# A change to a kernel

A Trainium2 kernel in raw Bass. Each change is traced through the code before it is run; then its result is given, and at the end why.

## The inputs

From the reference program:

~~~python
kernel_name = 'mk_decoder_postln_d4_seqx_r8_32d529'
~~~

The reference program's inputs, by name, type and shape:

~~~text
x: float32 [4, 256, 128]
ctx_1024: float32 [4, 256, 128]
mask_Bx1xSxS2_ik1: int32 [4, 1, 256, 256]
L0_attn_A_log: float32 [128, 16]
L0_attn_W_xdt: float32 [64, 128]
L0_attn_b_xdt: float32 [64]
L0_attn_W_dt: float32 [128, 64]
L0_attn_b_dt: float32 [128]
L0_attn_W_B: float32 [16, 128]
L0_attn_b_B: float32 [16]
L0_attn_W_C: float32 [16, 128]
L0_attn_b_C: float32 [16]
L0_attn_D: float32 [128]
L0_xattn_Wq: float32 [128, 128]
L0_xattn_bq: float32 [128]
L0_xattn_Wk: float32 [128, 128]
L0_xattn_bk: float32 [128]
L0_xattn_Wv: float32 [128, 128]
L0_xattn_bv: float32 [128]
L0_xattn_Wo: float32 [128, 128]
L0_xattn_bo: float32 [128]
L0_ffn_qw: float32 [128, 128]
L0_ffn_qb: float32 [128]
L0_ffn_kw: float32 [128, 32]
L0_ffn_kb: float32 [32]
L0_ffn_vw: float32 [128, 32]
L0_ffn_vb: float32 [32]
L0_ffn_ow: float32 [128, 128]
L0_ffn_ob: float32 [128]
L0_ffn_gate_w: float32 [128, 8]
L0_ffn_w1: float32 [8, 128, 256]
L0_ffn_w2: float32 [8, 256, 128]
L0_ffn_norm1_w: float32 [128]
L0_ffn_norm2_w: float32 [128]
L1_attn_weight: float32 [2048, 128]
L1_xattn_w_q: float32 [128, 128]
L1_xattn_w_k: float32 [128, 128]
L1_xattn_w_v: float32 [128, 128]
L1_xattn_w_o: float32 [128, 128]
L1_ffn_Wg: float32 [128, 8]
L1_ffn_bg: float32 [8]
L1_ffn_W1: float32 [8, 128, 256]
L1_ffn_b1: float32 [8, 256]
L1_ffn_W2: float32 [8, 256, 128]
L1_ffn_b2: float32 [8, 128]
L2_attn_w_qkv: float32 [128, 384]
L2_attn_b_qkv: float32 [384]
L2_attn_w_out: float32 [128, 128]
L2_attn_b_out: float32 [128]
L2_xattn_adj: float32 [256, 256]
L2_xattn_Wq: float32 [128, 128]
L2_xattn_bq: float32 [128]
L2_xattn_Wk: float32 [128, 128]
L2_xattn_bk: float32 [128]
L2_xattn_Wv: float32 [128, 128]
L2_xattn_bv: float32 [128]
L2_xattn_Wo: float32 [128, 128]
L2_xattn_bo: float32 [128]
L2_ffn_gate_w: float32 [8, 128]
L2_ffn_w1: float32 [8, 512, 128]
L2_ffn_w2: float32 [8, 128, 512]
L2_ffn_w3: float32 [8, 512, 128]
L3_attn_Wq: float32 [128, 1024]
L3_attn_Wk: float32 [128, 1024]
L3_attn_Wv: float32 [128, 1024]
L3_attn_Wo: float32 [1024, 128]
L3_attn_Kq: float32 [16, 64, 64]
L3_attn_Kk: float32 [16, 64, 64]
L3_xattn_Wq: float32 [128, 128]
L3_xattn_Wkv: float32 [16, 128]
L3_xattn_Wc: float32 [128, 128]
L3_ffn_Wr: float32 [128, 8]
L3_ffn_br: float32 [8]
L3_ffn_W1: float32 [8, 128, 256]
L3_ffn_b1: float32 [8, 256]
L3_ffn_W2: float32 [8, 256, 128]
L3_ffn_b2: float32 [8, 128]
~~~

## The kernel

This version passes the check below. Parts that the changes do not touch are left out, as marked.

~~~python
from collections import deque
from contextlib import ExitStack
import concourse.bass as bass
from concourse import mybir
B, S, D = 4, 256, 128
NH, DH = 16, 8
NT = B * S
TPB = S // 128
NTT = NT // 128
NE = 8
SCALE = float(DH) ** -0.5
NEG = -1e30
CAPACITY = int(1.25 * NT * 2 / NE)
LN_EPS = 1e-5
RMS_EPS = 1e-6
NSTATE, DT_RANK = 16, 64
NSCAN = 3
DISPATCHED = 2
BY_PE = 2
NBLOCK, NGROUP, PER_GROUP = 15, 5, 3
HD, FD = 64, 64
PART_ROWS = ((slice(0, 3), slice(3, 6, 2), slice(4, 5)), (slice(0, 1), slice(1, 6, 4), slice(2, 5)))
ROWS_K = 6 * DH
SHIFT_ROW = ROWS_K
ROWS_ALL = ROWS_K + 2
NPAIR = NH // 2
HALF = NPAIR // 2
NBUF_P = 8
NBUF_L = 8
NFEAT = 5
NEARLY = 7
NROWS = 3
SLOT_HEAD = [s // 2 + NPAIR * (s % 2) for s in range(NH)]
VALUE_HEAD = [SLOT_HEAD[8 * r + 4 * half + j] for half in range(2) for r in range(2) for j in range(4)]
OUT_HEAD = [SLOT_HEAD[8 * r + 4 * half + j] for r in range(2) for j in range(4) for half in range(2)]
CROSS = (0, 3, 5)
BIASED = {0: 0, 1: 1, 4: 2, 5: 3}
SELF_WIDE = 2
CAUSAL = 4
MASKED = 5
GATHERED = 6
SUBLAYERS = [("mamba", 0), ("attn", 0), ("attn", 1), ("moe", 0), ("attn", 2), ("attn", 3), ("moe", 1),
             ("attn", 4), ("attn", 5), ("moe", 2), ("linear", 0), ("attn", 6), ("moe", 3)]
SUB_OF = {x: s for s, x in enumerate(SUBLAYERS)}
LAST = len(SUBLAYERS) - 1
RMS_SUBLAYERS = (2, 3)
MOE_F = (256, 256, 512, 256)
PE, ACT, DVE, POOL, SP = range(5)
COST = {
# ... lines 50 to 70 left out
LANDING = {"SC": 2.2, "BL": 2.5, "YS": 2.2, "YG": 2.2, "RL": 2.1, "ROWS": 4.2, "SHIFT": 3.2, "GB": 2.2, "GL": 2.5, "LD": 2.5, "LW": 4.0}
KB_PER_US = 400.0
KB = {"RH": 256, "RL": 512, "ROWS": 768, "SHIFT": 8, "GB": 8, "GL": 256, "BL": 192, "YS": 192, "LW": 1024,
      ("LD", "w"): 2048, ("LD", "part"): 2048, ("LD", "wide"): 1024, ("LD", "mask"): 1536, ("LD", "mask2"): 512, ("LD", "mask3"): 512, ("LD", "lin"): 2048,
      ("LD", "select"): 576, ("LD", "ctx"): 128, ("LD", "zero"): 1920}
HOP = 0.2
NARROW = ("LB", "SM", "P2", "MT", "MB", "MC")
TO_NARROW, TO_WIDE = 0.09, 0.04
PIPE = 0.2
FILL, FILL_OVER, FILL_ONE = 0.9, 0.3, 0.22
LOOK_BACK, ENOUGH = 3.4, 0.85
TABLE = {"P2": "exp", "LF": "exp", "DZ": "exp", "MX": "exp", "DL": "exp"}
TABLE_LOAD = 1.4
# ... lines 84 to 105 left out
def table(st):
    if st[0] == "MH":
        return ("gelu", "gelu", None, None)[st[1]]
    if st[0] == "DH":
        return "silu"
    if st[:2] == ("GATE", 1):
        return "exp"
    return TABLE.get(st[0])
def finish_steps(s, b):
    steps = [("STAT", s, b)]
    if SUBLAYERS[s] == ("moe", 0):
        steps.append(("STAT2", s, b))
    steps.append(("NORM", s, b))
    if s != LAST:
        steps.append(("XT", s, b))
    return steps
def weighing(a, b, g):
    return ("PV" if g % 2 else "PA", a, b, g // 2)
def expert_units(m):
    return [(e, f) for e in range(NE) for f in range(MOE_F[m] // 256)]
UNITS = [(0, 0), (0, 1), (0, 2), (0, 3), (1, 0), (1, 1), (1, 2), (1, 3),
# ... lines 127 to 129 left out
def attention_behind(s):
    return SUBLAYERS[s + 1][1] if s < LAST and SUBLAYERS[s + 1][0] == "attn" and SUBLAYERS[s + 1][1] in BIASED else None
# ... lines 132 to 147 left out
        chain = []
# ... lines 149 to 188 left out
    def x_of(s, b):
        return [("XT", s - 1, b)] if s else []
    def at(n):
        return UNITS[n]
    def narrow_before(n):
        n -= 1
        while n >= 0 and at(n)[0] == SELF_WIDE:
            n -= 1
        return [at(n)] if n >= 0 else []
    def out_read(n):
        if n < 0:
            return []
        return [("STAT", SUB_OF[("attn", SELF_WIDE)], at(n)[1])] if at(n)[0] == SELF_WIDE else [("OT", *at(n))]
    def routed_before(m, b, back):
        order = [(m, b) for m in range(4) for b in range(B) if m != DISPATCHED]
        i = order.index((m, b)) - back
        return order[i] if i >= 0 else None
    def unit_before(m, b, u, back):
        units = expert_units(m)
        i = b * len(units) + units.index(u) - back
        return (m, i // len(units), *units[i % len(units)]) if i >= 0 else None
# ... lines 210 to 283 left out
        before = routed_before(m, b, 2)
# ... lines 285 to 287 left out
        before = routed_before(m, b, 1)
# ... lines 289 to 352 left out
        before = ([("SM", MASKED, b - 1, NPAIR - 1)] if way == 0 else [("P2", MASKED, b - 1, NPAIR - 1)]) if b else []
# ... lines 354 to 356 left out
        before = unit_before(m, b, (e, f), 8)
# ... lines 358 to 367 left out
        before = routed_before(m, b, 2)
# ... lines 369 to 430 left out
SYMBOLS = "abcdefghijklmnopqrstuvwxyzABCDEFGHIJKLMNOPQRSTUVW"
ORDER = (
# ... lines 433 to 455 left out
def kbytes(st):
    return KB.get(st[0], KB.get(st[:2], 0))
# ... lines 458 to 467 left out
        st = queues[j][heads[j]]
# ... lines 469 to 507 left out
PSUM_STEPS = ("SM", "P2", "PA", "ZV", "Z", "V", "QK", "MT", "OT", "OX", "Y", "XT", "GATE", "RANK", "GB", "DT", "DZ", "BC", "MY", "MB", "MC", "MN", "MH", "BI", "YT",
              "SLOT", "BT", "DH", "DG", "DX", "DO",
              "GQ", "GS", "GT", "GM", "LC", "LV", "LF", "LT", "LA", "LO", "LN", "LB", "LY", "FILL")
def stat_source(st):
    kind, a = SUBLAYERS[st[1]]
    return ({"mamba": "MY", "linear": "LY", "moe": "YT", "attn": "Y"}[kind],) + ((a,) if kind in ("moe", "attn") else ()) + (st[2],)
def released_by(st):
    if st[0] == "YC":
        return ("BI", *st[1:])
    if st[0] == "PV":
        return ("PA", *st[1:])
    if st[0] == "MY":
        return ("MN", st[1])
    if st[0] == "LR":
        return ("LN", *st[1:])
    if st[0] == "STAT" and SUBLAYERS[st[1]] not in (("attn", SELF_WIDE), ("moe", DISPATCHED)):
        return stat_source(st)
    return None
HELD_FOR = ("PA", "LN", "MN", "BI", "MY", "Y", "LY", "YT")
WIDE_STEPS = {"SM": 2, "P2": 2}
def banks_of(st):
    return WIDE_STEPS.get(st[0], 1)
def decoder(nc, I, scratch, gate_rows_out, lin_out, slots_in, slots_out, out):
    fp32, bf16, u32, i32 = mybir.dt.float32, mybir.dt.bfloat16, mybir.dt.uint32, mybir.dt.int32
    ALU, ACT, AX = mybir.AluOpType, mybir.ActivationFunctionType, mybir.AxisListType
# ... lines 533 to 535 left out
    for st in steps:
# ... lines 537 to 541 left out
        if st[0] in PSUM_STEPS:
# ... lines 543 to 545 left out
    with ExitStack() as ctx:
        def sb(name, shape, dt=fp32):
            return ctx.enter_context(nc.sbuf_tensor(name, shape, dt))
        def sem(name):
            return ctx.enter_context(nc.semaphore(name))
        bank = [ctx.enter_context(nc.psum_tensor(f"bank{i}", [128, 512], fp32)) for i in range(8)]
        def psum(st, j=0):
            return bank[place[st, j]]
        x_tok = sb("x_tok", [128, NTT, D])
        xT = sb("xT", [128, NT])
        ctxT = sb("ctxT", [128, NT])
        res = sb("res", [128, B, TPB, D])
# ... lines 558 to 566 left out
        QKR = sb("QKR", [128, NROWS, 2, NPAIR, S], bf16)
        V = sb("V", [128, 2, TPB, NH, 32])
# ... lines 569 to 571 left out
        P = sb("P", [128, NBUF_P, TPB * S])
# ... lines 573 to 577 left out
        ident = sb("ident", [128, 128])
        identb = sb("identb", [128, 128], bf16)
        not_yet = sb("not_yet", [128, S + 128])
        earlier = sb("earlier", [128, 128])
        ones = sb("ones", [128, 128])
        iota = sb("iota", [128, S])
        gate_w = sb("gate_w", [128, 4, NE])
# ... lines 585 to 601 left out
        rank = sb("rank", [128, TPB, NE])
        pick = sb("pick", [128, 32], bf16)
        gT = sb("gT", [NE, 2, S])
        memT = sb("memT", [128, S])
        ctx_tok = sb("ctx_tok", [128, TPB, D])
        def carve(kb, *shape):
            n = 1
            for k in shape:
                n *= k
            v = room[:, int(kb * 256):int(kb * 256) + n]
            if len(shape) > 1:
                names = " ".join(f"a{i}" for i in range(len(shape)))
                v = v.rearrange(f"p ({names}) -> p {names}", **{f"a{i}": k for i, k in enumerate(shape)})
            return v
# ... lines 616 to 641 left out
        ZW = D + 2
# ... lines 643 to 647 left out
        def features(i):
            if i >= NEARLY:
                return le[:, (i - NEARLY) % NFEAT]
            if i < 4:
                flat = P[:, 2 * i:2 * i + 2, :].rearrange("p n s -> p (n s)")
            else:
                flat = QKR[:, i - 4, 0].rearrange("p i s -> p (i s)").bitcast(fp32)
            return flat.rearrange("p (h a f) -> p h a f", a=2, f=FD)
        lv, select, one_of, den = carve(52, TPB, NH, HD), carve(60, 8, 128), carve(64, 5, 32), carve(65, S)
# ... lines 657 to 662 left out
        def weight(a, j):
            if a == SELF_WIDE and j < 2:
                return by_dim
            return wA[:, 4 * a + j - (0 if a < SELF_WIDE else 2 if (a, j) == (SELF_WIDE, 2) else 3), :]
        one_col = sb("one_col", [128, 1])
        clipped, masked = sem("clipped"), sem("masked")
        lmax_v = sb("lmax", [128, 8, 2])
        lden = sb("lden", [128, 2, NH])
        filled = {k: sem(f"{k}_filled") for k in PSUM_STEPS if k not in ("MN", "LN", "BI", "FILL", "GT", "GM")}
        read = {k: sem(f"{k}_read") for k in PSUM_STEPS if k not in ("FILL", "GT", "GM")}
        for x in (filled, read):
            x["GT"] = x["GM"] = x["GQ"]
        filled["MA"] = sem("MA_filled")
        filled["MO"], filled["LM"], filled["PV"] = sem("MO_filled"), sem("LM_filled"), sem("PV_filled")
        den_done, den_part, den_rest = sem("den_done"), sem("den_part"), sem("den_rest")
        lin_stored, lin_loaded = sem("lin_stored"), sem("lin_loaded")
        consts = sem("consts")
        rows_split = sem("rows_split")
        side_in = sem("side_in")
        loaded, mamba_in = sem("loaded"), sem("mamba_in")
        rows_stored_to = [sem("rows_stored_to0"), sem("rows_stored_to1")]
        rem_done, mid_done, split_done, rows_in = sem("rem_done"), sem("mid_done"), sem("split_done"), [sem(f"rows_in{i}") for i in range(NROWS)]
        shift_in = [[sem(f"shift_in{i}_{h}") for h in range(2)] for i in range(NROWS)]
        mask_more = [sem("mask2_in"), sem("mask3_in")]
        experts_in, EXPERTS_IN = sem("experts_in"), (32, 64, 112, 144)
        shift_done, bias_sum, bias_split = sem("shift_done"), sem("bias_sum"), sem("bias_split")
        first_max = sem("first_max")
        stat_done, rstd_done, norm_done, residual_done = sem("stat_done"), sem("rstd_done"), sem("norm_done"), sem("residual_done")
        dve_chain, act_chain, pool_chain = sem("dve_chain"), sem("act_chain"), sem("pool_chain")
        dz_act, dz_dve, abar_done, scan_done, gated_done, state_out = (
            sem("dz_act"), sem("dz_dve"), sem("abar_done"), sem("scan_done"), sem("gated_done"), sem("state_out"))
        top_done, gate_exp, gates_done, ranked = sem("top_done"), sem("gate_exp"), sem("gates_done"), sem("ranked")
        rows_stored, gb_in, scaled = [sem("rows_stored0"), sem("rows_stored1")], [sem(f"gb_in{k}") for k in range(4)], sem("scaled")
        slots_done = sem("slots_done")
        scattered, blocks_in, blocks_out = sem("scattered"), [sem(f"blocks_in{i}") for i in range(2)], [sem(f"blocks_out{i}") for i in range(2)]
        back_in = [sem(f"back_in{i}") for i in range(2)]
        lexp_done, lsum_done, lfeat_done, out_done = (
            sem("lexp_done"), sem("lsum_done"), sem("lfeat_done"), sem("out_done"))
        units = [st for st in steps if st[0] == "QK"]
        unit = {(st[1], st[2]): i for i, st in enumerate(units)}
        exps = [(st, p) for st in steps if st[0] == "P2" for p in range(2)]
        exp_no = {(*st[1:3], st[3] + NPAIR * p): i + 1 for i, (st, p) in enumerate(exps)}
        def weighs(n):
            (_, a, b, i), p = exps[n]
            return ("ZV", b, i + NPAIR * p) if a == SELF_WIDE else weighing(a, b, i // 2)
        def last_scores(n):
            return ("P2", units[n][1], units[n][2], NPAIR - 1)
        STATS = [st for st in steps if st[0] in ("STAT", "STAT2")]
# ... lines 711 to 714 left out
        def scaled_by(eng, m, b, e):
            eng.wait_ge(scaled, scale_no[("HG", m, b, e, 0)])
        def slot_of(b, e):
            return (b * NE + e) % 8
        def slot_free(eng, m, b, e):
            before = b * NE + e - 8
            if before >= 0:
                full(eng, ("MO", m, before // NE, before % NE, 0))
        def block_no(st):
            return NBLOCK * st[1] + st[2]
        def block_at(i):
            return i // NBLOCK, i % NBLOCK
        def group_no(st):
            return NGROUP * st[1] + st[2]
        def last_unit(m):
            return (NE - 1, MOE_F[m] // 256 - 1)
        def finished(eng, st):
            eng.wait_ge(read[st[0]], emptied.get(st, banks_of(st) * count[st]))
        def full(eng, st):
            eng.wait_ge(filled[st[0]], banks_of(st) * count[st])
        split_maxima = [st for st in steps if st[0] == "SM" and st[1] in (CAUSAL, MASKED)]
        def causal_before(st, p):
            return 2 * split_maxima.index(st) + p + 1
        def sides(n):
            return 1 if units[n][1] == SELF_WIDE else 2
        def sides_before(n):
            return sum(sides(i) for i in range(n))
        def head_no(st, p):
            return 2 * (count[st] - 1) + p + 1
        block = ctx.enter_context(nc.Block())
        N_MAMBA, N_LIN = 2, 3
        N_LOADED0 = 10
        @block.sync
        def _(sp):
            def load(dst, name, to):
                sp.dma_start(dst, I[name]).then_inc(to, 16)
            load(xT[:, :], "xT", mamba_in)
            load(small, "scan_w", mamba_in)
            load(ctxT[:, :], "ctxT", loaded)
            load(wA[:, :, :], "w_attn", loaded)
            load(by_dim, "by_dim", loaded)
            load(bqk[:, :, :], "b_qk", loaded)
            load(bvo[:, :, :, :], "b_vo", loaded)
            load(gate_w[:, :, :], "gate_w", loaded)
            load(gate_b[:, :, :], "gate_b", loaded)
            load(b1[:, :, :, :], "b1", loaded)
            load(b2[:, :, :], "b2", loaded)
            load(norm_w[:, :, :], "norm_w", loaded)
            for i in range(2):
                load(lraw_w[64 * i:64 * i + 64, :, :, :], f"lin_w{i}", lin_loaded)
            load(lraw_k, "lin_k", lin_loaded)
            load(w1s[0], "w1_0", experts_in)
            load(w2s[0], "w2_0", experts_in)
            def store(n, q, part):
                rows = scratch[n % 2, q, PART_ROWS[q][part]].rearrange("r p t -> p r t")
                sp.dma_start(rows, (parts[:, n % 2, 0, 2 - part, :] if q >= sides(n) else parts[:, n % 2, q, part, :]).unsqueeze(1).to_broadcast([128, rows.shape[1], S])).then_inc(rows_stored_to[n % 2], 16)
            def store_last(n):
                at = scratch[n % 2, 0, PART_ROWS[0][2].start]
                to_keys = 6 + PART_ROWS[1][0].start - PART_ROWS[0][2].start
                rows = bass.AP(at.tensor, at.offset, [[S, 128], [to_keys * 128 * S, 2], [1, S]])
                if sides(n) == 1:
                    x = parts[:, n % 2, 0, 2, :].unsqueeze(1).to_broadcast([128, 2, S])
                else:
                    x = parts[:, n % 2].rearrange("p q w t -> p (q w) t")[:, 2:4, :]
                sp.dma_start(rows, x).then_inc(rows_stored_to[n % 2], 16)
            for st in steps:
                if st[0] == "RH":
                    n = unit[st[1:]]
                    finished(sp, ("QK", *st[1:]))
                    if n >= 2:
                        sp.wait_ge(rows_in[(n - 2) % NROWS], 64 * ((n - 2) // NROWS + 1))
                    store(n, 0, 0)
                    store(n, 1, 2)
                elif st[0] == "RL":
                    n = unit[st[1:]]
                    sp.wait_ge(mid_done, sides_before(n + 1))
                    store(n, 0, 1)
                    store(n, 1, 1)
                    sp.wait_ge(split_done, sides_before(n + 1))
                    store_last(n)
                elif st[0] == "ROWS":
                    n = unit[st[1:]]
                    sp.wait_ge(rows_stored_to[n % 2], 80 * (n // 2 + 1))
                    if n >= NROWS:
                        full(sp, last_scores(n - NROWS))
                        if st[1] == GATHERED:
                            sp.wait_ge(filled["LT"], 2 * NEARLY)
                    else:
                        sp.wait_ge(consts, 2)
                    for q in range(2):
                        for p in range(2):
                            sp.dma_start(QKR[64 * p:64 * p + ROWS_K, n % NROWS, q, :, :],
                                         scratch[n % 2, q, :, 64 * p:64 * p + 64, :].rearrange("r (d h) t -> r d h t", d=DH)).then_inc(rows_in[n % NROWS], 16)
                elif st[0] == "SHIFT":
                    _, a, b, h = st
                    n = unit[(a, b)]
                    finished(sp, ("MT", a, b, h))
                    for p in range(2):
                        row = 64 * p + SHIFT_ROW
                        sp.dma_start(QKR[row:row + 2, n % NROWS, 0, HALF * h:HALF * (h + 1), :], msT[NPAIR * p:NPAIR * (p + 1), n % 2, h, :]).then_inc(shift_in[n % NROWS][h], 16)
                elif st[0] == "LW":
                    finished(sp, ("LC", 1, 1))
                    sp.dma_start(lin_out, lraw).then_inc(lin_stored, 16)
                elif st[0] == "GB":
                    _, m, b = st
                    finished(sp, st)
                    sp.dma_start(gate_rows_out[b], gT[:, b % 2, :]).then_inc(rows_stored[b % 2], 16)
                elif st == ("LD", "zero"):
# ... lines 823 to 850 left out
                elif st == ("LD", "wide"):
                    full(sp, ("MY", B - 1))
                    load(wide_w, "wide_w", side_in)
                elif st[:2] == ("LD", "w"):
                    m = st[2]
                    if m == 3:
                        full(sp, ("LA", B - 1, NH - 1))
                        sp.wait_ge(filled["LT"], count[("LT", 1, B - 1, TPB - 1, 1, 1)])
                        full(sp, ("LO", B - 1, 7))
                        load(w1s[m], f"w1_{m}", experts_in)
                    load(w2s[m], f"w2_{m}", experts_in)
                elif st[:2] == ("LD", "part"):
                    m = st[2]
                    if st[3]:
                        load(w3, "w3_2", experts_in)
                    else:
                        full(sp, ("MO", m - 1, B - 1, *last_unit(m - 1)))
                        if m == DISPATCHED:
                            full(sp, ("ZV", B - 1, NH - 1))
                            sp.wait_ge(norm_done, max(count[("NORM", SUB_OF[("moe", 0)], b)] for b in range(B)))
                        load(w1s[m], f"w1_{m}", experts_in)
                elif st == ("LD", "mask"):
                    full(sp, ("ZV", B - 1, NH - 1))
                    load(adj, "adj", side_in)
                    load(mask[:, 0], "mask0", side_in)
                    load(mask[:, 1], "mask1", side_in)
                elif st[0] == "LD" and st[1] in ("mask2", "mask3"):
                    b = int(st[1][4]) - 2
                    sp.wait_ge(bias_sum, max(count[("BIAS", b, way)] for way in range(2)))
                    load(mask[:, b], st[1], mask_more[b])
                elif st == ("LD", "lin"):
                    sp.wait_ge(read["P2"], 2 * count[("P2", MASKED, B - 1, NPAIR - 1)])
                    sp.wait_ge(lin_stored, 16)
                    sp.wait_ge(lin_loaded, 16 * N_LIN + 32)
                    load(lw[:, 2, :], "lin_v", lin_loaded)
                    load(lw[:, 3, :], "lin_o", lin_loaded)
                    sp.dma_start(lw[:, 0:2, :], lin_out).then_inc(lin_loaded, 16)
                elif st == ("LD", "select"):
                    full(sp, ("DO", 1, NBLOCK - 1))
                    load(select, "select", lin_loaded)
                    load(one_of, "one_of", lin_loaded)
                elif st[:2] == ("LD", "ctx"):
                    b = st[2]
                    if b:
                        full(sp, ("GM", b - 1))
                    sp.dma_start(ctx_tok[:, :, :], I["ctx"][:, TPB * b:TPB * (b + 1), :]).then_inc(side_in, 16)
                elif st[0] == "NORM" and st[1] == LAST:
                    b = st[2]
                    sp.wait_ge(norm_done, count[st])
                    sp.dma_start(out[b].rearrange("(t p) d -> p t d", p=128),
                                 x_tok[:, TPB * b:TPB * (b + 1), :]).then_inc(out_done, 16)
            sp.wait_ge(out_done, 16 * B)
        def wide_sum(b):
            return og[:, unit[(SELF_WIDE, b)] % 2, 0, :].rearrange("p (t d) -> p t d", d=D)
        @block.tensor
        def _(pe):
            def src(a, b):
                if a == GATHERED:
                    return memT[:, :]
                return (ctxT if a in CROSS else xT)[:, b * S:(b + 1) * S]
            def wait_x(s, b):
                if s:
                    finished(pe, ("XT", s - 1, b))
            pe.wait_ge(consts, 1)
            pe.wait_ge(mamba_in, 16 * N_MAMBA)
            for st in steps:
                k = st[0]
                if k in PSUM_STEPS:
                    for j in range(banks_of(st)):
                        if held[st, j] and held[st, j][0][0] != "FILL":
                            old, nth = held[st, j]
                            pe.wait_ge(read[old[0]], emptied.get(old, banks_of(old) * (count[old] - 1) + nth + 1))
                    bk = psum(st)
                last = None
                if k == "FILL":
                    for _ in range(st[2]):
                        nc.tensor.matmul(bk[:, :], identb[:, :], identb[:, :].unsqueeze(1).to_broadcast([128, 4, 128]), start=True, stop=True, skip_group_check=True)
                elif k == "DT":
                    last = nc.tensor.matmul(bk[0:DT_RANK, 0:S], wx_dt[:, :], xT[:, S * st[1]:S * (st[1] + 1)], start=True, stop=True)
                elif k == "DZ":
                    finished(pe, ("DT", st[1]))
                    last = nc.tensor.matmul(bk[:, 0:S], w_dt[0:DT_RANK, :], xdt[0:DT_RANK, S * st[1]:S * (st[1] + 1)], start=True, stop=True)
                elif k == "BC":
                    last = nc.tensor.matmul(bk[0:96, 0:S], wBC, xT[:, S * st[1]:S * (st[1] + 1)], start=True, stop=True)
                elif k in ("MB", "MC"):
                    _, n, b = st
                    pe.wait_ge(rows_split, b + 1)
                    row = n + NSTATE * int(k == "MC")
                    last = nc.tensor.matmul(bk[:, 0:S], pick[0:96, row:row + 1].to_broadcast([96, 128]), row_parts[:, S * b:S * (b + 1)], start=True, stop=True)
                elif k == "MA":
                    _, n, b = st
                    pe.wait_ge(gated_done, count[st])
                    last = nc.tensor.matmul(psum(("MN", b))[:, 0:S], ident[:, :], gc[:, (count[st] - 1) % NSCAN, :], start=(n == 0), stop=(n == NSTATE - 1), skip_group_check=True)
                elif k == "MY":
                    b = st[1]
                    pe.wait_ge(state_out, b + 1)
                    for t in range(TPB):
                        last = nc.tensor.transpose(bk[:, t * 128:(t + 1) * 128], yacc[:, b * S + t * 128:b * S + (t + 1) * 128], ident[:, :])
                elif k == "XT":
                    _, s, b = st
                    pe.wait_ge(norm_done, count[("NORM", s, b)])
                    for t in range(TPB):
                        last = nc.tensor.transpose(bk[:, t * 128:(t + 1) * 128], x_tok[:, TPB * b + t, :], ident[:, :])
                elif k == "GQ":
                    b = st[1]
                    wait_x(SUB_OF[("attn", GATHERED)], b)
                    last = nc.tensor.matmul(bk[:, 0:S], weight(SELF_WIDE, 2), xT[:, b * S:(b + 1) * S], start=True, stop=True)
                elif k == "GS":
                    _, b, t = st
# ... lines 960 to 973 left out
                elif k == "QK":
                    _, a, b = st
                    if unit[(a, b)] == 0:
                        pe.wait_ge(loaded, 16 * N_LOADED0)
                    wait_x(SUB_OF[("attn", a)], b)
                    if a == GATHERED:
                        finished(pe, ("GM", b))
                    for j, x in enumerate((xT[:, b * S:(b + 1) * S], src(a, b))[:sides(unit[(a, b)])]):
                        w = weight(a, j)
                        last = nc.tensor.matmul(bk[:, j * S:(j + 1) * S], w, x, start=True, stop=True)
# ... lines 984 to 991 left out
                elif k == "Z":
                    _, b, i = st
                    pe.wait_ge(side_in, 16)
                    wait_x(SUB_OF[("attn", SELF_WIDE)], b)
                    x = xT[:, b * S + (i // 4) * 128:b * S + (i // 4 + 1) * 128]
                    last = nc.tensor.matmul(bk[:, :], x, wide_w[:, 512 * (i % 4):512 * (i % 4 + 1)], start=True, stop=True)
                elif k == "SM":
                    _, a, b, i = st
                    n = unit[(a, b)]
                    buf = n % NROWS
                    if i == 0:
                        pe.wait_ge(rows_in[buf], 64 * (n // NROWS + 1))
                    for t in range(TPB):
                        nk = (t + 1) * 128 if a == CAUSAL else S
                        for p in range(2):
                            rows = slice(64 * p, 64 * p + ROWS_K)
                            last = nc.tensor.matmul(psum(st, p)[:, t * S:t * S + nk], QKR[rows, buf, 0, i, t * 128:(t + 1) * 128], QKR[rows, buf, 1, i, 0:nk],
                                                    start=True, stop=True, skip_group_check=True)
                            if t == TPB - 1 and p == 0:
                                last.then_inc(filled[k], 1)
                elif k == "MT":
# ... lines 1013 to 1015 left out
                    for t in range(TPB):
                        last = nc.tensor.matmul(bk[0:NH, t * 128:(t + 1) * 128], ms[:, n % 2, h, t, :], identb[:, :], start=True, stop=True)
                elif k == "P2":
                    _, a, b, i = st
                    n = unit[(a, b)]
                    buf = n % NROWS
                    if i % HALF == 0:
                        pe.wait_ge(shift_in[buf][i // HALF], 32 * (n // NROWS + 1))
                    if a == MASKED:
                        pe.wait_ge(bias_split, b + 1)
                        for p in range(BY_PE):
                            for w in range(3):
                                nc.tensor.matmul(psum(st, p)[:, :], identb[:, :], bias_parts[:, w, :], start=(w == 0), stop=False, skip_group_check=True)
                    for t in range(TPB):
                        q0 = t * 128 if a == CAUSAL else 0
                        for p in range(2):
                            rows = slice(64 * p, 64 * p + ROWS_ALL)
                            last = nc.tensor.matmul(psum(st, p)[:, t * S:t * S + S - q0], QKR[rows, buf, 1, i, t * 128:(t + 1) * 128], QKR[rows, buf, 0, i, q0:S],
                                                    start=not (a == MASKED and p < BY_PE), stop=True, skip_group_check=True)
                            if t == TPB - 1 and p == 0:
                                last.then_inc(filled[k], 1)
# ... lines 1037 to 1078 left out
                elif k == "GATE":
                    _, m, b = st
                    wait_x(SUB_OF[("moe", m)], b)
                    for t in range(TPB):
                        last = nc.tensor.matmul(bk[:, t * NE:(t + 1) * NE], xT[:, b * S + t * 128:b * S + (t + 1) * 128], gate_w[:, m, :], start=True, stop=True)
                elif k == "RANK":
                    _, m, b = st
                    pe.wait_ge(gates_done, count[("GATE", 0, b)])
                    flat = chosen[:, TPB * b:TPB * (b + 1), :].rearrange("p t e -> p (t e)")
                    nc.tensor.matmul(bk[:, 0:TPB * NE], earlier[:, :], flat, start=True, stop=True)
                    last = nc.tensor.matmul(bk[:, TPB * NE:2 * TPB * NE], ones[:, :], flat, start=True, stop=True)
                elif k == "GB":
                    _, m, b = st
# ... lines 1092 to 1219 left out
        def _(act):
            chain = [0]
            def link(ins):
                chain[0] += 1
                ins.then_inc(act_chain, 1)
                act.wait_ge(act_chain, chain[0])
            nc.scalar.preload_act_table_set("natural_log_exp_and_others")
            act.wait_ge(mamba_in, 16 * N_MAMBA)
            link(nc.scalar.activation(negA[:, :], negA[:, :], ACT.Exp))
            link(nc.scalar.mul(negA[:, :], negA[:, :], -1.0))
            for st in steps:
# ... lines 1231 to 1243 left out
                elif k == "DL":
                    c = slice(S * st[1], S * (st[1] + 1))
                    nc.scalar.activation(softp[:, c], softp[:, c], ACT.Ln, bias=one_col[:, 0:1]).then_inc(dz_act, 1)
                elif k == "MX":
                    _, n, b = st
# ... lines 1249 to 1260 left out
                elif k == "XT":
                    _, s, b = st
                    full(act, st)
                    nc.scalar.copy(xT[:, b * S:(b + 1) * S], bk[:, 0:S]).then_inc(read[k], 1)
                elif k == "GQ":
                    full(act, st)
# ... lines 1267 to 1285 left out
                elif k == "QK":
# ... lines 1287 to 1289 left out
                    if n == 0:
                        act.wait_ge(loaded, 16 * N_LOADED0)
                    if n >= 2:
                        act.wait_ge(split_done, sides_before(n - 1))
# ... lines 1294 to 1304 left out
                elif k == "Z":
# ... lines 1306 to 1309 left out
                    else:
                        act.wait_ge(consts, 3)
                    nc.scalar.copy(Z[:, b % 2, i // 4, 4 * (i % 4):4 * (i % 4) + 4, 0:D], bk[:, :].rearrange("p (h d) -> p h d", d=D)).then_inc(read[k], 1)
                elif k == "MT":
# ... lines 1314 to 1316 left out
                    if n >= 2:
                        act.wait_ge(shift_in[(n - 2) % NROWS][h], 32 * ((n - 2) // NROWS + 1))
                    nc.scalar.copy(msT[:, n % 2, h, :], bk[0:NH, 0:S]).then_inc(read[k], 1)
                elif k == "P2":
# ... lines 1321 to 1452 left out
                elif k == "LO":
                    _, b, g = st
                    full(act, st)
                    if b:
                        full(act, ("LY", b - 1))
                    else:
                        full(act, ("OT", MASKED, B - 1))
                    nc.scalar.copy(loT[:, g, :], bk[:, 0:S]).then_inc(read[k], 1)
        @block.gpsimd
        def _(pool):
            chain = [0]
            def link(ins):
                chain[0] += 1
                ins.then_inc(pool_chain, 1)
                pool.wait_ge(pool_chain, chain[0])
            for m in (ident, identb):
                link(nc.gpsimd.memset(m[:, :], 0.0))
                link(nc.gpsimd.affine_select(out=m[:, :], in_=m[:, :], compare_op=ALU.not_equal, fill=1.0, base=0, pattern=[[-1, 128]], channel_multiplier=1))
            nc.gpsimd.memset(ones[:, :], 1.0).then_inc(pool_chain, 1)
            nc.gpsimd.memset(one_col[:, :], 1.0).then_inc(pool_chain, 1)
            chain[0] += 2
            link(nc.gpsimd.memset(minus_half[:, :], -0.5))
            link(nc.gpsimd.memset(earlier[:, :], 1.0))
            link(nc.gpsimd.affine_select(out=earlier[:, :], in_=earlier[:, :], compare_op=ALU.is_ge, fill=0.0, base=-1, pattern=[[1, 128]], channel_multiplier=-1))
            link(nc.gpsimd.memset(not_yet[:, :], 0.0))
            diagonals = not_yet[:, :].rearrange("p (x s) -> p x s", s=128)[:, 0:3:2, :]
            link(nc.gpsimd.affine_select(out=diagonals, in_=diagonals, compare_op=ALU.is_ge, fill=NEG, base=0, pattern=[[0, 2], [-1, 128]], channel_multiplier=1))
            link(nc.gpsimd.iota(iota_i[:, :], pattern=[[1, S]], base=0, channel_multiplier=0))
            link(nc.gpsimd.tensor_tensor(pick[:, :], identb[:, 0:32], identb[:, 32:64], ALU.add))
            link(nc.gpsimd.tensor_tensor(pick[:, :], pick[:, :], identb[:, 64:96], ALU.add))
            nc.gpsimd.tensor_copy(iota[:, :], iota_i[:, :]).then_inc(consts, 1)
            nc.gpsimd.memset(QKR[:, :, 1], -1.0).then_inc(consts, 1)
            for st in steps:
                k = st[0]
                if k == "ME":
                    i = count[st]
                    finished(pool, ("MC", *st[1:]))
                    pool.wait_ge(scan_done, i)
                    if i > NSCAN:
                        pool.wait_ge(filled["MA"], i - NSCAN)
                    at = (i - 1) % NSCAN
                    nc.gpsimd.tensor_tensor(gc[:, at, :], hs[:, at, :], cs[:, at, :], ALU.mult).then_inc(gated_done, 1)
                elif k == "MS":
                    _, a, b, h = st
                    n = unit[(a, b)]
                    finished(pool, ("SM", a, b, HALF * h + HALF - 1))
                    if a in (CAUSAL, MASKED):
                        pool.wait_ge(first_max, causal_before(("SM", a, b, HALF * h + HALF - 1), 1))
                    if n >= 2:
                        full(pool, ("MT", units[n - 2][1], units[n - 2][2], h))
                    top_of = mx[:, n % 2].rearrange("p t (q i) -> p t q i", q=2)[:, :, :, HALF * h:HALF * (h + 1)]
                    hi, low = (ms[:, n % 2, h].rearrange("p t (q w i) -> p t q w i", q=2, w=2)[:, :, :, w, :] for w in range(2))
                    link(nc.gpsimd.tensor_copy(hi, top_of))
                    nc.gpsimd.tensor_tensor(low, top_of, hi, ALU.subtract).then_inc(shift_done, 1)
                elif k == "BP":
                    b = st[1]
                    pool.wait_ge(bias_sum, count[("BIAS", b, 1)])
                    if b:
                        full(pool, ("P2", MASKED, b - 1, NPAIR - 1))
                    else:
                        full(pool, ("MO", 1, B - 1, *last_unit(1)))
                    link(nc.gpsimd.tensor_copy(bias_parts[:, 0, :], biasf[:, 1, :]))
                    link(nc.gpsimd.tensor_tensor(bias_rest, biasf[:, 1, :], bias_parts[:, 0, :], ALU.subtract))
                    link(nc.gpsimd.tensor_copy(bias_parts[:, 1, :], bias_rest))
                    nc.gpsimd.tensor_tensor(bias_parts[:, 2, :], bias_rest, bias_parts[:, 1, :], ALU.subtract).then_inc(bias_split, 1)
                elif k == "LR":
                    b = st[1]
                    if b == 0:
                        pool.wait_ge(lin_loaded, 16 * N_LIN + 80 + 32)
                        link(nc.gpsimd.tensor_copy(chosen_rows, select))
                    for part in range(2):
                        pool.wait_ge(den_part, 2 * b + part + 1)
                        nc.gpsimd.tensor_tensor(den_parts if part else den[:, :], den[:, :], den_near, ALU.subtract).then_inc(den_rest, 1)
                elif k == "CM":
                    for p in range(2):
                        e = head_no(("P2", *st[1:]), p)
                        pool.wait_ge(read["P2"], e)
                        diagonals = P[:, (e - 1) % NBUF_P, 0:S + 128].rearrange("p (x s) -> p x s", s=128)[:, 0:3:2, :]
                        nc.gpsimd.affine_select(out=diagonals, in_=diagonals, compare_op=ALU.is_ge, fill=0.0, base=0,
                                                pattern=[[0, 2], [1, 128]], channel_multiplier=-1).then_inc(masked, 1)
                elif k == "SC":
                    _, pair, t = st
                    pool.wait_ge(lin_loaded, 16 * N_LIN + 32)
                    pool.wait_ge(slots_done, 2 * pair + 1)
                    if pair:
                        pool.wait_ge(scattered, 16 * 4 * TPB)
                    for w in range(2):
                        at = 8 * pair + 2 * t + w
                        nc.gpsimd.indirect_dma_start(slots_in[pair], bass.IndirectOffsetOnAxis(ap=slot_at[:, at:at + 1], axis=0),
                                                     x_tok[:, 2 * TPB * pair + t, :], None).then_inc(scattered, 16)
                elif k == "YG":
                    _, pair, t = st
                    for r in range(2):
                        pool.wait_ge(blocks_out[r], 16 * sum(i % 2 == r for i in range(NGROUP * (pair + 1))))
                    if pair:
                        pool.wait_ge(stat_done, stat_no[("STAT", SUB_OF[("moe", DISPATCHED)], t // TPB)])
                    else:
                        pool.wait_ge(split_done, sides_before(unit[(MASKED, B - 1)] + 1))
                    for w in range(2):
                        at = 8 * pair + 2 * t + w
                        nc.gpsimd.indirect_dma_start(back[:, t, w, :], None, slots_out[pair],
                                                     bass.IndirectOffsetOnAxis(ap=slot_at[:, at:at + 1], axis=0)).then_inc(back_in[t // TPB], 16)
                elif k == "XB":
                    _, s, b = st
                    if count[st] == 1:
                        pool.wait_ge(loaded, 16 * N_LOADED0)
                    full(pool, ("XT", s, b))
                    x, a = x_tok[:, TPB * b:TPB * (b + 1), :], attention_behind(s)
                    if a == 1:
                        link(nc.gpsimd.tensor_copy(x_before[:, TPB * b:TPB * (b + 1), :], x))
                    nc.gpsimd.tensor_tensor(x, x, bvo[:, BIASED[a], 1:2, :].to_broadcast([128, TPB, D]), ALU.add).then_inc(residual_done, 1)
                elif k in ("STAT", "STAT2"):
                    _, s, b = st
                    no = stat_no[st]
                    rms = k == "STAT" and SUBLAYERS[s] in (("attn", 1), ("moe", 0))
                    pool.wait_ge(stat_done, no)
                    link(nc.gpsimd.tensor_scalar(rstd[:, b, :], mv[:, b, :, 1], RMS_EPS if rms else LN_EPS, None, ALU.add))
                    nc.gpsimd.tensor_tensor(rstd[:, b, :], rstd[:, b, :], minus_half[:, :], ALU.pow).then_inc(rstd_done, 1)
                elif k == "SPLIT":
                    _, a, b = st
                    n = unit[(a, b)]
                    finished(pool, ("QK", a, b))
                    if n >= 2:
                        pool.wait_ge(rows_stored_to[n % 2], 80 * (n // 2))
                    for q in range(sides(n)):
                        x = qk32[:, n % 2, q, :]
                        nc.gpsimd.tensor_tensor(x, x, parts[:, n % 2, q, 2 * q, :], ALU.subtract).then_inc(rem_done, 1)
                    for q in range(sides(n)):
                        pool.wait_ge(mid_done, sides_before(n) + q + 1)
                        nc.gpsimd.tensor_tensor(parts[:, n % 2, q, 2 - 2 * q, :], qk32[:, n % 2, q, :], parts[:, n % 2, q, 1, :], ALU.subtract).then_inc(split_done, 1)
                elif st == ("Z", 0, 0):
                    full(pool, ("MY", B - 1))
                    nc.gpsimd.memset(Z[:, :, :, :, D:D + 1].rearrange("p b t h o -> p (b t h o)"), 1.0).then_inc(consts, 1)
                elif k == "LS":
                    i = count[st]
                    pool.wait_ge(lsum_done, i)
                    x = features(i - 1).rearrange("p h a f -> p (h a) f")
                    nc.gpsimd.tensor_tensor(x, x, lden[:, (i - 1) % 2].unsqueeze(2).to_broadcast([128, 16, FD]), ALU.mult).then_inc(lfeat_done, 1)
                elif k == "LA":
                    i = count[st]
                    finished(pool, st)
                    diagonals = P[:, (i - 1) % NBUF_L, 0:S + 128].rearrange("p (x s) -> p x s", s=128)[:, 0:3:2, :]
                    nc.gpsimd.affine_select(out=diagonals, in_=diagonals, compare_op=ALU.is_ge, fill=0.0, base=0,
                                            pattern=[[0, 2], [1, 128]], channel_multiplier=-1).then_inc(masked, 1)
        @block.vector
        def _(dve):
            chain = [0]
            def link(ins):
                chain[0] += 1
                ins.then_inc(dve_chain, 1)
                dve.wait_ge(dve_chain, chain[0])
            V_ = nc.vector
            link(V_.memset(V[:, :, :, :, :], 0.0))
            for half in range(2):
                link(V_.memset(V[:, :, :, 8 * half:8 * half + 8, 16 * half + DH:16 * half + DH + 1], 1.0))
            dve.wait_ge(mamba_in, 16 * N_MAMBA)
            def statistics(src, b, rms):
                for t in range(TPB):
                    V_.bn_stats(stats[:, t, :], src[:, t, :]).then_inc(dve_chain, 1)
                chain[0] += TPB
                dve.wait_ge(dve_chain, chain[0])
                for t in range(TPB):
                    last = V_.bn_aggr(mv[:, b, t, :], stats[:, t, :])
                    if rms or t < TPB - 1:
                        last.then_inc(dve_chain, 1)
                        chain[0] += 1
                if rms:
                    dve.wait_ge(dve_chain, chain[0])
                    for t in range(TPB):
                        last = V_.scalar_tensor_tensor(out=mv[:, b, t, 1:2], in0=mv[:, b, t, 0:1], scalar=mv[:, b, t, 0:1],
                                                       in1=mv[:, b, t, 1:2], op0=ALU.mult, op1=ALU.add)
                        if t < TPB - 1:
                            last.then_inc(dve_chain, 1)
                            chain[0] += 1
                last.then_inc(stat_done, 1)
            for st in steps:
                k = st[0]
                bk = psum(st) if k in PSUM_STEPS else None
                if k == "BC":
                    c = slice(S * st[1], S * (st[1] + 1))
                    full(dve, st)
# ... lines 1634 to 1640 left out
                elif k == "DL":
                    c = slice(S * st[1], S * (st[1] + 1))
                    dve.wait_ge(dz_act, st[1] + 1)
                    link(V_.scalar_tensor_tensor(out=dt[:, c], in0=zb[:, c], scalar=0.0, in1=softp[:, c], op0=ALU.max, op1=ALU.add))
                    V_.tensor_tensor(dtu[:, c], dt[:, c], xT[:, c], ALU.mult).then_inc(dz_dve, 1)
                    dve.wait_ge(dz_dve, st[1] + 1)
                elif k == "MB":
# ... lines 1648 to 1657 left out
                elif k == "MY":
                    b = st[1]
                    c = slice(b * S, (b + 1) * S)
                    dve.wait_ge(filled["MA"], NSTATE * (b + 1))
                    V_.scalar_tensor_tensor(out=yacc[:, c], in0=xT[:, c], scalar=vecs[:, 1:2], in1=psum(("MN", b))[:, 0:S], op0=ALU.mult, op1=ALU.add).then_inc(read["MN"], 1)
                    dve.wait_ge(read["MN"], b + 1)
                    V_.tensor_tensor(yacc[:, c], yacc[:, c], xT[:, c], ALU.add).then_inc(state_out, 1)
                elif k == "STAT":
                    _, s, b = st
# ... lines 1667 to 1699 left out
                elif k == "STAT2":
# ... lines 1701 to 1705 left out
                    link(V_.tensor_tensor(res[:, b], res[:, b], x_before[:, TPB * b:TPB * (b + 1), :], ALU.add))
                    statistics(res[:, b], b, False)
                elif k == "NORM":
                    _, s, b = st
# ... lines 1710 to 1944 left out
def kernel(**inputs):
# ... lines 1946 to 1952 left out
    def tokens(a):
        return a.reshape(NTT, 128, D).transpose(1, 0, 2)
    def all_heads(a, n):
        return np.repeat(a.reshape(a.shape[:-1] + (n, DH)), NH // n, axis=-2).reshape(a.shape[:-1] + (D,))
# ... lines 1957 to 1979 left out
    def by_dim(a):
        return np.swapaxes(a.reshape(a.shape[:-1] + (2, NPAIR, DH)), -1, -2).reshape(a.shape)
    def by_head(a, order):
        return a.reshape(a.shape[:-1] + (NH, DH))[..., order, :].reshape(a.shape)
# ... lines 1984 to 1986 left out
    def both_ways(a):
        pair = np.stack([a, np.swapaxes(a, -1, -2)], axis=-3)
        pair = pair.reshape(pair.shape[:-2] + (TPB, 128, S))
        return np.moveaxis(pair, -2, 0).reshape((128,) + pair.shape[:-3] + (TPB * S,))
# ... lines 1991 to 1996 left out
    def up(a):
        return a.transpose(1, 0, 2)
    def down(a):
        return a.reshape(NE, -1, 128, D).transpose(2, 0, 1, 3)
    def rows(a):
        return np.broadcast_to(a[None], (128,) + a.shape)
# ... lines 2003 to 2013 left out
    scan_w[:, 192:288] = np.tile(np.concatenate([w["L0_attn_W_B"].T, w["L0_attn_W_C"].T], axis=1), (1, 3))
    scan_w[:, 288:304] = w["L0_attn_A_log"]
    scan_w[:, 304], scan_w[:, 305], scan_w[0:DT_RANK, 306] = w["L0_attn_b_dt"], w["L0_attn_D"], w["L0_attn_b_xdt"]
    scan_w[0:96, 307] = np.tile(np.concatenate([w["L0_attn_b_B"], w["L0_attn_b_C"]]), 3)
# ... lines 2018 to 2041 left out
    ins = {k: nc.dram_tensor(f"in_{k}", a.shape, mybir.dt.from_np(a.dtype), kind="ExternalInput").ap() for k, a in arrays.items()}
    out = nc.dram_tensor("out", (B, S, D), mybir.dt.float32, kind="ExternalOutput").ap()
    scratch = nc.dram_tensor("split_rows", (2, 2, 6, 128, S), mybir.dt.bfloat16, kind="Internal").ap()
    gate_rows_out = nc.dram_tensor("gate_rows", (B, NE, S), mybir.dt.float32, kind="Internal").ap()
    lin_out = nc.dram_tensor("linear_weights", (128, 2, 1024), mybir.dt.float32, kind="Internal").ap()
    slots_in, slots_out = ([nc.dram_tensor(f"{name}{i}", (128 * NBLOCK, D), mybir.dt.float32, kind="Internal").ap() for i in range(2)] for name in ("slots_in", "slots_out"))
# ... lines 2048 to 2051 left out
~~~

## The check

Each version is built for the chip and then run in the instruction-level simulator with its race detector on. The run must end, and the outputs must be finite and agree with the reference within bounds. A version can fail by a data race, a semaphore race, a deadlock, NaN or inf, wrong values, a read of memory that it has not written, or a refusal by the build. The simulator fills memory that was never written with NaN and refuses most reads of bytes that still belong to an earlier tile. The race detector takes semaphore waits and drains, with what follows from them, as order. Queue order serves between TensorE's matmuls and transposes, except in the row-tile case below; on another engine it does not order a compute instruction's write after an earlier compute instruction's read, whatever the distance. It also counts as data races, when nothing orders them, two engines on one PSUM bank and 32-partition quadrant, reads included; two matmuls from different row tiles of one tiling mode into one bank and quadrant; and two Pool instructions in which different Q7 cores both read or both write the same 16 partitions, the cores being counted from each operand's start partition. A wait on an engine's compute instruction covers its earlier compute instructions. Most reads of SBUF or PSUM bytes last written under another tensor's name are refused, padding included.

## Change 1, to the kernel above

~~~diff
--- before.py
+++ after.py
@@ -679,7 +679,7 @@
         consts = sem("consts")
         rows_split = sem("rows_split")
         side_in = sem("side_in")
-        loaded, mamba_in = sem("loaded"), sem("mamba_in")
+        loaded, mamba_in, others_in, first_rows_set = sem("loaded"), sem("mamba_in"), sem("others_in"), sem("first_rows_set")
         rows_stored_to = [sem("rows_stored_to0"), sem("rows_stored_to1")]
         rem_done, mid_done, split_done, rows_in = sem("rem_done"), sem("mid_done"), sem("split_done"), [sem(f"rows_in{i}") for i in range(NROWS)]
         shift_in = [[sem(f"shift_in{i}_{h}") for h in range(2)] for i in range(NROWS)]
@@ -748,8 +748,9 @@
         def _(sp):
             def load(dst, name, to):
                 sp.dma_start(dst, I[name]).then_inc(to, 16)
-            load(xT[:, :], "xT", mamba_in)
+            sp.dma_start(xT[:, 0:S], I["xT"][:, 0:S]).then_inc(mamba_in, 16)
             load(small, "scan_w", mamba_in)
+            sp.dma_start(xT[:, S:], I["xT"][:, S:]).then_inc(others_in, 16)
             load(ctxT[:, :], "ctxT", loaded)
             load(wA[:, :, :], "w_attn", loaded)
             load(by_dim, "by_dim", loaded)
@@ -801,6 +802,7 @@
                             sp.wait_ge(filled["LT"], 2 * NEARLY)
                     else:
                         sp.wait_ge(consts, 2)
+                        sp.wait_ge(first_rows_set, 1)
                     for q in range(2):
                         for p in range(2):
                             sp.dma_start(QKR[64 * p:64 * p + ROWS_K, n % NROWS, q, :, :],
@@ -911,10 +913,13 @@
             def wait_x(s, b):
                 if s:
                     finished(pe, ("XT", s - 1, b))
-            pe.wait_ge(consts, 1)
             pe.wait_ge(mamba_in, 16 * N_MAMBA)
+            begun = False
             for st in steps:
                 k = st[0]
+                if not begun and k not in ("DT", "BC"):
+                    pe.wait_ge(consts, 1)
+                    begun = True
                 if k in PSUM_STEPS:
                     for j in range(banks_of(st)):
                         if held[st, j] and held[st, j][0][0] != "FILL":
@@ -926,11 +931,15 @@
                     for _ in range(st[2]):
                         nc.tensor.matmul(bk[:, :], identb[:, :], identb[:, :].unsqueeze(1).to_broadcast([128, 4, 128]), start=True, stop=True, skip_group_check=True)
                 elif k == "DT":
+                    if st[1]:
+                        pe.wait_ge(others_in, 16)
                     last = nc.tensor.matmul(bk[0:DT_RANK, 0:S], wx_dt[:, :], xT[:, S * st[1]:S * (st[1] + 1)], start=True, stop=True)
                 elif k == "DZ":
                     finished(pe, ("DT", st[1]))
                     last = nc.tensor.matmul(bk[:, 0:S], w_dt[0:DT_RANK, :], xdt[0:DT_RANK, S * st[1]:S * (st[1] + 1)], start=True, stop=True)
                 elif k == "BC":
+                    if st[1]:
+                        pe.wait_ge(others_in, 16)
                     last = nc.tensor.matmul(bk[0:96, 0:S], wBC, xT[:, S * st[1]:S * (st[1] + 1)], start=True, stop=True)
                 elif k in ("MB", "MC"):
                     _, n, b = st
@@ -1468,9 +1477,12 @@
             for m in (ident, identb):
                 link(nc.gpsimd.memset(m[:, :], 0.0))
                 link(nc.gpsimd.affine_select(out=m[:, :], in_=m[:, :], compare_op=ALU.not_equal, fill=1.0, base=0, pattern=[[-1, 128]], channel_multiplier=1))
-            nc.gpsimd.memset(ones[:, :], 1.0).then_inc(pool_chain, 1)
-            nc.gpsimd.memset(one_col[:, :], 1.0).then_inc(pool_chain, 1)
-            chain[0] += 2
+            link(nc.gpsimd.memset(one_col[:, :], 1.0))
+            link(nc.gpsimd.tensor_tensor(pick[:, :], identb[:, 0:32], identb[:, 32:64], ALU.add))
+            nc.gpsimd.tensor_tensor(pick[:, :], pick[:, :], identb[:, 64:96], ALU.add).then_inc(consts, 1)
+            pool.wait_ge(consts, 1)
+            link(nc.gpsimd.memset(QKR[:, 1:NROWS, 1], -1.0))
+            link(nc.gpsimd.memset(ones[:, :], 1.0))
             link(nc.gpsimd.memset(minus_half[:, :], -0.5))
             link(nc.gpsimd.memset(earlier[:, :], 1.0))
             link(nc.gpsimd.affine_select(out=earlier[:, :], in_=earlier[:, :], compare_op=ALU.is_ge, fill=0.0, base=-1, pattern=[[1, 128]], channel_multiplier=-1))
@@ -1478,10 +1490,7 @@
             diagonals = not_yet[:, :].rearrange("p (x s) -> p x s", s=128)[:, 0:3:2, :]
             link(nc.gpsimd.affine_select(out=diagonals, in_=diagonals, compare_op=ALU.is_ge, fill=NEG, base=0, pattern=[[0, 2], [-1, 128]], channel_multiplier=1))
             link(nc.gpsimd.iota(iota_i[:, :], pattern=[[1, S]], base=0, channel_multiplier=0))
-            link(nc.gpsimd.tensor_tensor(pick[:, :], identb[:, 0:32], identb[:, 32:64], ALU.add))
-            link(nc.gpsimd.tensor_tensor(pick[:, :], pick[:, :], identb[:, 64:96], ALU.add))
             nc.gpsimd.tensor_copy(iota[:, :], iota_i[:, :]).then_inc(consts, 1)
-            nc.gpsimd.memset(QKR[:, :, 1], -1.0).then_inc(consts, 1)
             for st in steps:
                 k = st[0]
                 if k == "ME":
@@ -1605,6 +1614,7 @@
             link(V_.memset(V[:, :, :, :, :], 0.0))
             for half in range(2):
                 link(V_.memset(V[:, :, :, 8 * half:8 * half + 8, 16 * half + DH:16 * half + DH + 1], 1.0))
+            nc.vector.memset(QKR[:, 0, 1], -1.0).then_inc(first_rows_set, 1)
             dve.wait_ge(mamba_in, 16 * N_MAMBA)
             def statistics(src, b, rms):
                 for t in range(TPB):
~~~

### Trace

1. Hunks in diff order.
 - Semaphores: two new names, `others_in` and `first_rows_set`.
 - SP loads: the single `xT` load becomes columns 0:256 on `mamba_in` and columns 256:1024 on `others_in`, with `scan_w` between.
 - SP `ROWS`: for n < 3 an added `sp.wait_ge(first_rows_set, 1)`.
 - PE start: `pe.wait_ge(consts, 1)` moves into the loop, before the first step whose kind is neither `DT` nor `BC`.
 - PE `DT` and `BC`: for batch > 0 a wait `others_in` >= 16.
 - Pool prologue: `one_col` and `pick` come earlier, and the second `pick` add carries the first `consts` increment. Then `QKR[:, 1:NROWS, 1]` and `ones` follow. The old `pick` lines and the old full QKR memset go.
 - DVE prologue: `nc.vector.memset(QKR[:, 0, 1], -1.0).then_inc(first_rows_set, 1)`.

2. Does `mamba_in` still reach its waits? `N_MAMBA` is 2. The increments are 16 from `xT[:, 0:S]` and 16 from `scan_w`, total 32. PE, ACT and DVE all wait for 32, the full total, so no partial mixture can meet it. The third DMA posts to `others_in` alone, total 16, waited at 16. The Trainium skill's DMA page warns that two DMAs on one semaphore can fill each other's count; waiting for the whole sum avoids that. `loaded` keeps ten loads, ctxT through norm_w, matching `N_LOADED0 = 10`.

3. Are the DMA slices legal? The destinations are [128, 256] and [128, 768], and the sources are the same column ranges of `I["xT"]`, whose shape matches `xT[:, :]` = [128, 1024]. The two ranges meet at 256 without overlap, so every byte is still written under the name `xT`.

4. Who reads `xT` columns 256 and up early? On PE, `DT` and `BC` for batch 1 to 3 wait `others_in` first; batch 0 reads columns 0:256 and needs only `mamba_in`. On DVE, `DL` does `V_.tensor_tensor(dtu[:, c], dt[:, c], xT[:, c], ALU.mult)` with only a `mamba_in` wait of its own. For batch 1: DVE waits `dz_act` >= 2, which ACT's `DL` raises on `softp`, the result behind PE's `DZ` 1. PE's `DZ` has `finished(pe, ("DT", st[1]))` and comes after `DT` 1, which waited `others_in`. For batch 3 the same chain holds with `dz_act` >= 4. The ACT lines between `DZ` and `DL` are left out, but the dependence of `DL` on `DZ` is that of the data.

5. `MY` on DVE also reads `xT[:, c]`. It first waits `filled["MA"]` >= 16(b+1), from PE matmuls that consumed Pool's `gc`, which came from DVE's scan after `DL` b. PE's own earlier wait gives the order too. ACT's `XT` write into `xT` comes after `NORM`, later still. Later `QK` and `GATE` reads follow `wait_x`. The split load is therefore ordered before each printed reader and writer.

6. Recount `consts`. Before: iota copy 1, QKR memset 2, `Z` ones 3. After: second `pick` add 1, iota copy 2, `Z` ones 3. All are Pool increments; `pool.wait_ge(consts, 1)` follows the first. The waits are PE at 1, SP at 2 and ACT at 3, so the totals agree. The chain counter formerly did `chain[0] += 2` for two unlinked memsets; both are now in `link`, which adds one each, so `pool_chain` stays equal to its own counter. The `consts`-tagged add does not touch that counter.

7. Is `pick` built from finished data? `identb` is memset and selected under links before it. The first `pick` add is linked, so the second, which reads `pick`, waits for all eight cores. This satisfies the Trainium skill's GPSIMD warning that consecutive Pool instructions are no barrier between cores. All operands start at partition 0 in any case.

8. What does PE's `consts` >= 1 cover now? `ident`, `identb`, `one_col` and `pick`, since everything up to there is linked. `DT` and `BC` read only `wx_dt` or `wBC` and `xT`, so running them before the wait needs none of these. Steps of other engines also pass through the `begun` test, so the wait can only come earlier than the first PE use. `FILL` (`identb`), `MB` (`pick`) and `MA` (`ident`) all follow it. Pool's prologue waits on Pool alone, so PE cannot be caught in a cycle.

9. ACT's `DL` reads `one_col[:, 0:1]` with no `consts` wait of its own. It follows `DZ`, a step that is not `DT` or `BC`, so PE has waited `consts` >= 1 before issuing it. `one_col` was linked before that increment. Closed.

10. Constants no longer under `consts` >= 1: `ones`, `earlier`, `not_yet`, `minus_half`, `iota`. PE reads `earlier` and `ones` in `RANK`, after `gates_done` for moe 0. Before that, PE's first `MA` waits `gated_done`, raised by Pool's `ME` after the whole linked prologue; the check lets that wait cover Pool's earlier instructions. The iota copy precedes `ME` too. `minus_half` is Pool's own, linked. `not_yet` and `iota` have their DVE uses in lines left out; the work they belong to lies behind `norm_done`, which follows Pool's `rstd_done`. An unseen earlier use inside the mamba sublayer cannot be ruled out from the page, yet none is indicated.

11. Are all the -1 rows set before use? `P2` reads `QKR[rows, buf, 1, ...]` with 50 rows per half, rows 48 and 49 coming from the memset. Slot 0 is DVE's, slots 1 and 2 Pool's; together all three, without overlap. The `ROWS` DMA for n = 0, 1, 2 overwrites rows 0 to 47 of each half. SP waits `consts` >= 2, whose iota copy follows the linked Pool memset, and `first_rows_set` >= 1 for DVE's. PE waits `rows_in` >= 64 at `SM`, so it inherits both. For n = 3 SP has already waited and `last_scores(0)` guards reuse.

12. DVE's new memset has no link. Its neighbours are the `V` memsets before and the `mamba_in` wait after; none touches QKR. `SHIFT` and `features` use index 0 of the q dimension, not 1. It is a bf16 SBUF write, legal on DVE; Pool's view is the old one with 2 slots in place of 3. The port shared by DVE and Pool costs time only.

13. Semaphore space: the printed names add up to 154, or 156 with the two new ones. `first_rows_set` has one increment and only waits at 1. No SBUF grows.

14. Nothing traced fails. The riskiest new access is DVE's read of `xT[:, c]` for batches 1 to 3 without a wait on `others_in`; it is closed by `pe.wait_ge(others_in, 16)` in `DT` and the chain through `DZ` and `dz_act`. Second is the narrower `consts` >= 1, closed for `RANK` by `pe.wait_ge(gated_done, count[st])`. The residual risk sits in left-out lines that use a late constant early. The forecast is a pass.

Verdict before the run: it passes the check (chance of passing: 90 in 100).

### Result

The version passed the check.

## Why change 1 passed

A near version failed with a data race:

~~~text
RaceCondition: Single-core race (core 0)
READ(one_col) without proper synchronization with prior op WRITE(one_col) which is Pool instruction #14, but this READ is only synchronized with Pool instructions through #11.
Prior Instruction I-15175 :  PL Memset out=[dt.float32@one_col_set:[[1, 128], [1, 1]]] mode=Const constant=1065353216  update:S[pool_chain]++1
Current Instruction I-11175 : ACT Activation wait:S[act_chain]>=3 out=[dt.float32@room_set+16384:[[23040, 128], [1, 256]]] in=[dt.float32@room_set+16384:[[23040, 128], [1, 256]], dt.float32@one_col_set:[[1, 128], [1, 1]], 1, 0] func=ActivationFunctionType.Ln  update:S[dz_act]++1
~~~

From that version to this one:

~~~diff
--- before.py
+++ after.py
@@ -1478,11 +1478,10 @@
                 link(nc.gpsimd.memset(m[:, :], 0.0))
                 link(nc.gpsimd.affine_select(out=m[:, :], in_=m[:, :], compare_op=ALU.not_equal, fill=1.0, base=0, pattern=[[-1, 128]], channel_multiplier=1))
+            link(nc.gpsimd.memset(one_col[:, :], 1.0))
             link(nc.gpsimd.tensor_tensor(pick[:, :], identb[:, 0:32], identb[:, 32:64], ALU.add))
             nc.gpsimd.tensor_tensor(pick[:, :], pick[:, :], identb[:, 64:96], ALU.add).then_inc(consts, 1)
             pool.wait_ge(consts, 1)
             link(nc.gpsimd.memset(QKR[:, 1:NROWS, 1], -1.0))
-            nc.gpsimd.memset(ones[:, :], 1.0).then_inc(pool_chain, 1)
-            nc.gpsimd.memset(one_col[:, :], 1.0).then_inc(pool_chain, 1)
-            chain[0] += 2
+            link(nc.gpsimd.memset(ones[:, :], 1.0))
             link(nc.gpsimd.memset(minus_half[:, :], -0.5))
             link(nc.gpsimd.memset(earlier[:, :], 1.0))
~~~

The place where the change could most easily have broken is ACT's `DL`: `nc.scalar.activation(softp[:, c], softp[:, c], ACT.Ln, bias=one_col[:, 0:1])`. No printed line there waits on `consts`. For batch 0 its order reaches Pool only through PE: `DZ` is not `DT` or `BC`, so PE has passed `pe.wait_ge(consts, 1)`, and ACT consumes `DZ`'s result. That wait covers Pool only up to the instruction that makes the first `consts` increment, now the second `pick` add.

In this version `link(nc.gpsimd.memset(one_col[:, :], 1.0))` stands before that add. In the near version the `one_col` memset came after it, behind the `QKR[:, 1:NROWS, 1]` and `ones` memsets. The message fits: the write is Pool instruction #14 and the read is ordered only through #11. The second `pick` add, `QKR`, `ones` and `one_col` are consecutive, so #11 is likely the add, three before #14.

Before the change the first increment was on the `iota` copy, after every linked constant, which protected `one_col`. The deciding rule, that a wait on an engine's compute instruction covers its earlier compute instructions, is the check's; the message shows that it does not cover later ones.

The trace in hindsight. The forecast was right. Step 9 decided it, with step 8's list of what `consts` >= 1 now covers: `ident`, `identb`, `one_col`, `pick`. The recount agrees: `mamba_in` totals 32, `consts` reaches 3, the printed semaphores add up to 156.

Step 14 names the `xT` read and `RANK` as the riskiest places, while the near failure sits in step 9's. Step 4 rested on left-out ACT lines between `DZ` and `DL`, and step 10 on left-out uses of `not_yet` and `iota`. The pass settles both doubts as far as the simulator's detector sees; a run on the chip is not run.

To carry over. When a semaphore increment moves earlier in a prologue, list every constant written after it and find, for each reader on another engine, the wait that still covers that write, including readers ordered only through a third engine.
